# A change to a kernel

A Trainium2 kernel in raw Bass. Each change is traced through the code before it is run; then its result is given, and at the end why.

## The inputs

The reference program's inputs, by name, type and shape:

~~~text
L0_attn_x: float32 [8, 512, 128]
L0_attn_W_qkv: float32 [128, 384]
L0_attn_b_qkv: float32 [384]
L0_attn_W_out: float32 [128, 128]
L0_attn_b_out: float32 [128]
L0_ffn_gate_w: float32 [8, 128]
L0_ffn_w1: float32 [8, 512, 128]
L0_ffn_w2: float32 [8, 128, 512]
L0_ffn_w3: float32 [8, 512, 128]
L0_c: float32 [8, 128]
L0_wmod: float32 [128, 768]
~~~

## The kernel

This version passes the check below. Parts that the changes do not touch are left out, as marked.

~~~python
import concourse.bass as bass
from concourse import mybir
from contextlib import ExitStack
F32 = mybir.dt.float32
F32R = mybir.dt.float32r
BF16 = mybir.dt.bfloat16
I32, U32 = mybir.dt.int32, mybir.dt.uint32
ALU = mybir.AluOpType
ACT = mybir.ActivationFunctionType
AX = mybir.AxisListType
NB, L, D = 8, 512, 128
H, DK = 16, 8
T = NB * L
TB = L // 128
NT = T // 128
G, HG = 4, 4
E, FF = 8, 512
FB = FF // 128
NS = 2 * NT + E
SLOTS = NS * 128
EPS = 1e-5
SA, CA, GA, SB_, CB, GB = range(6)
BIG = 1e30
S_ROW = HG * DK
CONSTS, CONST_COLS = {}, 0
for _name, _cols in (("wout", D), ("gate_T", E), ("number", 128), ("before", 128), ("multiple", NT), ("partition", 1),
                     ("spare_row", NS), ("rank", NT * E)):
    CONSTS[_name] = (CONST_COLS, _cols)
    CONST_COLS += _cols
def clamp_gate(nc, dve, step, gate, sign, mag):
    step(nc.vector.tensor_scalar(sign, gate, 0.0, 2.0, ALU.is_ge, ALU.mult))
    step(nc.vector.tensor_scalar(mag, gate, -1.0, None, ALU.mult))
    step(nc.vector.tensor_tensor(mag, mag, gate, ALU.max))
    step(nc.vector.tensor_scalar(mag, mag, 0.25, None, ALU.max))
    step(nc.vector.scalar_tensor_tensor(gate, sign, -1.0, mag, ALU.add, ALU.mult))
def newton_rstd(nc, step, root, var, half):
    step(nc.vector.reciprocal(root, root))
    step(nc.vector.tensor_tensor(half, root, root, ALU.mult))
    step(nc.vector.tensor_tensor(half, half, var, ALU.mult))
    step(nc.vector.tensor_scalar(half, half, -0.5, 1.5, ALU.mult, ALU.add))
    step(nc.vector.tensor_tensor(root, root, half, ALU.mult))
def qkv_phase(nc, io, keep):
    ctx = ExitStack()
    with ctx:
        sb = lambda n, s, d=F32: ctx.enter_context(nc.sbuf_tensor("a_" + n, s, d))
        sem = lambda n: ctx.enter_context(nc.semaphore("a_" + n))
        ps = [ctx.enter_context(nc.psum_tensor(f"a_ps{i}", [128, 512], F32)) for i in range(8)]
        trans_ps, q_ps, k_ps, v_ps = ps[0:2], ps[2:4], ps[4:6], ps[6:8]
        mod, ident = keep["mod"], keep["ident"]
        csil = sb("csil", [128, NB])
        q_hi, q_lo, k_hi, k_lo = (keep[n] for n in ("q_hi", "q_lo", "k_hi", "k_lo"))
# ... lines 52 to 58 stand in the diff
        wqkv, wmod = sb("wqkv", [128, 3 * D]), sb("wmod", [128, 6 * D])
# ... lines 60 to 70 stand in the diff
        set_in, zeroed = sem("set_in"), sem("zeroed")
        one_rows = sb("one_rows", [128, 1])
        block = ctx.enter_context(nc.Block())
        @block.gpsimd
        def _(pool):
            v_aug = keep["v_aug"]
            pool.dma_start(keep["head_mask"][:], io["head_mask"]).then_inc(set_in, 16)
            pool.dma_start(one_rows[:], io["one_rows"]).then_inc(set_in, 16)
            nc.gpsimd.memset(keep["q_own"][:].bitcast(F32), 0.0)
            nc.gpsimd.memset(keep["q_pack"][:].bitcast(F32), 0.0)
            for part, value in ((slice(0, DK), 0.0), (slice(DK, 2 * DK), 1.0), (slice(2 * DK, 32), 0.0)):
                nc.gpsimd.memset(v_aug[:, :, :, :, part].rearrange("p a t j d -> p (a t j) d"), value)
            nc.gpsimd.memset(keep["k_pack"][:], 0.0).then_inc(zeroed, 1)
            pool.wait_ge(set_in, 32)
# ... lines 85 to 108 stand in the diff
                act.wait_ge(trans_done, b + 1)
                if not first:
                    act.wait_ge(v_done, b - 1)
                nc.scalar.activation(hT[:, par, :], trans_ps[par][:], ACT.Identity,
                                     bias=mod[:, SA, bass.ds(b, 1)], scale=mod[:, CA, bass.ds(b, 1)]).then_inc(hT_done, 1)
                cols = bass.ds(b * L, L)
                act.wait_ge(q_done, b + 1)
                nc.scalar.activation(q_hi[:, cols].bitcast(F32R), q_ps[par][:], ACT.Identity,
                                     bias=bias_qk[:, 0:1]).then_inc(hi_done, 1)
# ... lines 118 to 128 stand in the diff
            def step(ins):
# ... lines 130 to 185 stand in the diff
            for part in range(6):
                last = nc.tensor.matmul(ps[7][:, part * NB:(part + 1) * NB], wmod[:, part * D:(part + 1) * D],
                                        csil[:], start=True, stop=True)
            last.then_inc(mod_done, 1)
            pe.wait_ge(w_in, 64)
            pe.wait_ge(mod_copied, 1)
            def transpose_batch(b, par, first):
                pe.wait_ge(norm_done, b + 1)
                if not first:
                    pe.wait_ge(hT_done, b - 1)
                for t in range(TB):
                    last = nc.tensor.transpose(trans_ps[par][:, t * 128:(t + 1) * 128],
                                               norm[:, par, t, :], ident[:])
                last.then_inc(trans_done, 1)
            def project_batch(b, par, first):
                pe.wait_ge(hT_done, b + 1)
                if not first:
                    pe.wait_ge(lo_done, b - 1)
                nc.tensor.matmul(q_ps[par][:], wqkv[:, 0:D], hT[:, par, :], start=True, stop=True).then_inc(q_done, 1)
                nc.tensor.matmul(k_ps[par][:], wqkv[:, D:2 * D], hT[:, par, :], start=True, stop=True).then_inc(k_done, 1)
                for t in range(TB):
                    last = nc.tensor.matmul(v_ps[par][:, t * D:(t + 1) * D], hT[:, par, t * 128:(t + 1) * 128],
                                            wqkv[:, 2 * D:3 * D], start=True, stop=True)
                last.then_inc(v_done, 1)
            for first in (True,):
                transpose_batch(0, 0, first)
                transpose_batch(1, 1, first)
                project_batch(0, 0, first)
                project_batch(1, 1, first)
            with pe.Fori(1, NB // 2) as pair:
                for par in range(2):
                    transpose_batch(pair * 2 + par, par, False)
                for par in range(2):
                    project_batch(pair * 2 + par, par, False)
FILLS = [f for a in (0, 2) for f in (
    [(a, 3, 0)], [(a, 2, 0), (a, 0, 384)],
    [(a + 1, 3, 0)], [(a + 1, 2, 0), (a + 1, 0, 384)],
    [(a, 1, 0), (a + 1, 1, 256)])]
NF = len(FILLS)
KEY_COLS = {0: (0, 512), 1: (512, 384), 3: (896, 128)}
PAIR = 2560
SLOT_ORDER = "s0 t s1 f2 w0 f1 w1 f2 w2 w3 f2 s2 f1 s3 f2".split()
OWN_AT = (1, 3, 5, 7)
def attention_phase(nc, io, keep):
    ctx = ExitStack()
    with ctx:
        sb = lambda n, s, d=F32: ctx.enter_context(nc.sbuf_tensor("b_" + n, s, d))
        sem = lambda n: ctx.enter_context(nc.semaphore("b_" + n))
        pb = lambda n, w: ctx.enter_context(nc.psum_tensor("b_" + n, [128, w], F32))
        q_hi, q_lo, k_hi, k_lo = (keep[n] for n in ("q_hi", "q_lo", "k_hi", "k_lo"))
        q_bf, k_bf, v_all, ident = keep["q_bf"], keep["k_bf"], keep["v_all"], keep["ident"]
        q_own, q_pack, k_pack, v_aug = keep["q_own"], keep["q_pack"], keep["k_pack"], keep["v_aug"]
        head_mask, sums, den = keep["head_mask"], io["sums"], keep["den"]
        den_in, den_done, recip_out = sem("den_in"), sem("den_done"), sem("recip_out")
        k_own = sb("k_own", [128, 2, HG, L], F32R)
        probs = sb("probs", [128, 2, 2, PAIR])
        out_T = sb("out_T", [128, 2, L])
        neg_max = sb("neg_max", [HG, 2, L])
        row_max = sb("row_max", [128, 2, TB, HG])
        above_f = sb("above_f", [128, 128])
        ident_bf, above = sb("ident_bf", [128, 128], BF16), sb("above", [128, 128], BF16)
        ab_ps, c_ps, o_ps = pb("ab_ps", 2048), pb("c_ps", 512), pb("o_ps", 512)
        max_ps = [pb("max_ps0", 512), pb("max_ps1", 512)]
        const_in, const_cast, waited = sem("const_in"), sem("const_cast"), sem("waited")
        k_in = [sem(f"k_in{i}") for i in range(2)]
        q_in = [sem(f"q_in{i}") for i in range(2)]
        sums_out = [sem(f"sums_out{i}") for i in range(2)]
        q_own_done, fill_done, red_done = sem("q_own_done"), sem("fill_done"), sem("red_done")
        max_T_done, neg_done = sem("max_T_done"), sem("neg_done")
        own_pool, own_act = sem("own_pool"), sem("own_act")
        ab_done, c_done, exp_ab, exp_c = sem("ab_done"), sem("c_done"), sem("exp_ab"), sem("exp_c")
        masked, v_done, pv_done, o_copied = sem("masked"), sem("v_done"), sem("pv_done"), sem("o_copied")
        block = ctx.enter_context(nc.Block())
        U = NB * G
        PRO_FILLS = 2 * NF
        def batches(eng, slot):
            for g in range(G):
                slot(0, g, g)
            with eng.Fori(1, NB - 1) as b:
                for g in range(G):
                    slot(b, g, b * G + g)
            for g in range(G):
                slot(NB - 1, g, (NB - 1) * G + g)
        def ahead(u, n):
            return not isinstance(u, int) or u + n < U
        def first(u, n):
            return isinstance(u, int) and u < n
        def where(b, g, n):
            return b + (g + n) // G, (g + n) % G
# ... lines 275 to 283 left out
        def _(sp):
            sp.dma_start(above_f[:], io["above"]).then_inc(const_in, 16)
            def load(b, g):
                par, src, cols = g % 2, slice(S_ROW * g, S_ROW * (g + 1)), bass.ds(b * L, L)
                for slot, piece in ((1, k_hi), (2, k_lo), (3, k_hi)):
                    sp.dma_start(k_pack[S_ROW * slot:S_ROW * (slot + 1), par, :], piece[src, cols]).then_inc(k_in[par], 16)
                for slot, piece in ((1, q_hi), (2, q_hi), (3, q_lo)):
                    sp.dma_start(q_pack[S_ROW * slot:S_ROW * (slot + 1), par, :].bitcast(F32), piece[src, cols])\
# ... lines 292 to 294 left out
            def send_sums(b, g, u):
                sp.dma_start(sums[bass.ds(u * 128, 128), :], out_T[:, g % 2, :]).then_inc(sums_out[g % 2], 16)
# ... lines 297 to 323 left out
        def _(dve):
# ... lines 325 to 327 left out
            def own_head(b, g, j):
                rows = slice(S_ROW * g, S_ROW * (g + 1))
                nc.vector.tensor_scalar(q_own[rows, g, j, :], q_bf[rows, bass.ds(b * L, L)],
                                        head_mask[rows, j:j + 1], None, ALU.mult).then_inc(q_own_done, 1)
# ... lines 332 to 360 left out
        def _(pe):
            pe.wait_ge(const_cast, 2)
            def fill(bv, gv, v, f):
# ... lines 364 to 370 left out
                for j, i, c in FILLS[f]:
                    nc.tensor.matmul(bank[:, c:c + 128 * (i + 1)], q_own[:, gv, j, i * 128:(i + 1) * 128],
                                     k_bf[:, bass.ds(bv * L, 128 * (i + 1))], start=True, stop=False)
# ... lines 374 to 381 left out
            def scores(b, g, u, j):
                par, pair = g % 2, u * 2 + j // 2
# ... lines 384 to 390 left out
                for kt, (c, n) in KEY_COLS.items():
                    at = 1024 * (j % 2) + c
                    last = nc.tensor.matmul(ab_ps[:, at:at + n], k_own[:, par, j, kt * 128:(kt + 1) * 128],
                                            q_pack[:, par, L - n:L], start=True, stop=True)
                last.then_inc(ab_done, 1)
                if j % 2 == 0 and not (first(u, 1) and j == 0):
                    pe.wait_ge(exp_c, pair)
# ... lines 398 to 401 left out
            def weigh(u, par, kt):
                if kt == 0:
                    pe.wait_ge(masked, u * 10 + 10)
                    pe.wait_ge(v_done, u + 1)
                    if not first(u, 1):
                        pe.wait_ge(o_copied, u)
                for j in range(HG):
# ... lines 409 to 412 left out
                    last = nc.tensor.matmul(o_ps[32 * j:32 * j + 32, L - n:L], v_aug[:, par, kt, j, :],
# ... lines 414 to 442 left out
        def _(act):
            scale = DK ** -0.5
            def negate_max(v, par, bank):
                act.wait_ge(max_T_done, v + 1)
                nc.scalar.activation(neg_max[:, par, :].bitcast(F32R), max_ps[bank][0:HG, :], ACT.Copy,
                                     scale=-1.0).then_inc(neg_done, 1)
            def own_keys(b, g, u):
                act.wait_ge(k_in[g % 2], uses(b, g) * 48)
                for j in (2, 3):
                    nc.scalar.activation(k_own[:, g % 2, j, :], k_pack[:, g % 2, :], ACT.Copy,
                                         scale=head_mask[:, j:j + 1]).then_inc(own_act, 1)
            def augment(b, g, u):
                if not first(u, 2):
                    act.wait_ge(pv_done, u - 1)
                nc.scalar.activation(v_aug[:, g % 2, :, :, 0:DK],
                                     v_all[:, bass.ds(b * TB, TB), S_ROW * g:S_ROW * (g + 1)]
                                     .rearrange("p t (j d) -> p t j d", d=DK), ACT.Copy).then_inc(v_done, 1)
            def exps(b, g, u, pair):
                par = g % 2
                if pair == 0 and not first(u, 2):
                    act.wait_ge(pv_done, u - 1)
                for j in (0, 1):
                    act.wait_ge(ab_done, u * HG + 2 * pair + j + 1)
                    nc.scalar.activation(probs[:, par, pair, 1024 * j:1024 * (j + 1)], ab_ps[:, 1024 * j:1024 * (j + 1)],
                                         ACT.Exp, scale=scale).then_inc(exp_ab, 1)
                act.wait_ge(c_done, u * 2 + pair + 1)
                nc.scalar.activation(probs[:, par, pair, 2048:PAIR], c_ps[:], ACT.Exp, scale=scale).then_inc(exp_c, 1)
            def copy_sums(b, g, u):
# ... lines 471 to 473 left out
                nc.scalar.activation(out_T[:, g % 2, :], o_ps[:], ACT.Copy).then_inc(o_copied, 1)
# ... lines 475 to 491 left out
        def _(pool):
            def own_keys(b, g):
                pool.wait_ge(k_in[g % 2], uses(b, g) * 48)
                for j in (0, 1):
                    nc.gpsimd.tensor_tensor(k_own[:, g % 2, j, :], k_pack[:, g % 2, :],
                                            head_mask[:, j:j + 1].broadcast_to([128, L]), ALU.mult).then_inc(own_pool, 1)
# ... lines 498 to 501 left out
            def mask(b, g, u, pair):
                for j in (0, 1):
                    p = probs[:, g % 2, pair, 1024 * j:1024 * (j + 1)]
                    pool.wait_ge(exp_ab, u * HG + 2 * pair + j + 1)
# ... lines 506 to 508 left out
                pool.wait_ge(exp_c, u * 2 + pair + 1)
                pool.sem_inc(waited, 1)
                causal(probs[:, g % 2, pair, 2048:PAIR].rearrange("p (s n) -> p s n", s=2)[:, :, 0:128], 2)
# ... lines 512 to 520 left out
def route_phase(nc, io, keep):
    ctx = ExitStack()
    with ctx:
        sb = lambda n, s, d=F32: ctx.enter_context(nc.sbuf_tensor("c_" + n, s, d))
        sem = lambda n: ctx.enter_context(nc.semaphore("c_" + n))
        ps = [ctx.enter_context(nc.psum_tensor(f"c_ps{i}", [128, 512], F32)) for i in range(8)]
# ... lines 527 to 530 left out
        attn = sb("attn", [128, 2, L])
# ... lines 532 to 538 left out
        stats, mean_var = sb("stats", [128, 2, TB, 6]), sb("mean_var", [128, NT, 2])
        var, root, half = sb("var", [128, NT]), sb("root", [128, NT]), sb("half", [128, NT])
        norm, hT = sb("norm", [128, 2, TB, D]), sb("hT", [128, 2, L])
# ... lines 542 to 544 left out
        number_bf, before, ones = sb("number_bf", [128, 128], BF16), sb("before", [128, 128], BF16), sb("ones", [128, 128], BF16)
# ... lines 546 to 556 left out
        x_in = [sem(f"x_in{i}") for i in range(2)]
# ... lines 558 to 563 left out
        stats_done, aggr_done = sem("stats_done"), sem("aggr_done")
        chain, var_done, root_done = sem("dve_chain"), sem("var_done"), sem("root_done")
        h_done, trans_done = sem("h_done"), sem("trans_done")
        h_out = sem("h_out")
        hT_done, gate_done, logits_done = sem("hT_done"), sem("gate_done"), sem("logits_done")
        hi_done, lo_done = sem("hi_done"), sem("lo_done")
# ... lines 570 to 579 left out
        def weight_piece(piece):
            half_of, kind = slice(E // 2 * (piece // 4), E // 2 * (piece // 4 + 1)), piece % 4
# ... lines 582 to 584 left out
        def raw_piece(piece):
            half_of, kind = slice(E // 2 * (piece // 4), E // 2 * (piece // 4 + 1)), piece % 4
# ... lines 587 to 591 left out
        lanes = [a.bitcast(BF16).rearrange("p (t n) -> p t n", n=128)
                 for a in (flat4(norm), wout_ga[:].rearrange("p b c -> p (b c)"), ga_bias[:].rearrange("p b c -> p (b c)"), hT[:].rearrange("p a c -> p (a c)"))]
        @block.sync
        def _(sp):
            heads = sums.rearrange("(h r) n -> h r n", r=32)
            late = slice(H * EARLY, NB * H)
            def load_x(i):
                sp.dma_start(x1[:, NT // 2 * i:NT // 2 * (i + 1), :], io["x"][:, NT // 2 * i:NT // 2 * (i + 1), :]).then_inc(x_in[i], 16)
            def load_pv(b):
                sp.dma_start(pv[:, L * b:L * (b + 1)], heads[H * b:H * (b + 1), 0:DK, :]).then_inc(sums_in[b], 16)
            def load_recip(b):
                sp.dma_start(recip[:, L * b:L * (b + 1)],
                             recips[H * b:H * (b + 1), None, :].broadcast_to([H, DK, L])).then_inc(sums_in[b], 16)
# ... lines 605 to 627 left out
        def _(act):
            act.dma_start(consts[:], io["consts"]).then_inc(w_in, 16)
            act.dma_start(bias_out[:], io["bias_out"].partition_broadcast(128)).then_inc(w_in, 16)
            for part in range(3):
                act.wait_ge(parts_ps_done, part + 2)
                for i in range(2):
                    nc.scalar.activation(parts[:, part, 4 * i:4 * i + 4, :].rearrange("p b c -> p (b c)"), ps[2 + 2 * part + i][:],
                                         ACT.Copy).then_inc(parts_done, 1)
            def copy_hT(b):
                act.wait_ge(trans_done, b + 1)
                if b >= 2:
                    act.wait_ge(gate_done, b - 1)
                nc.scalar.activation(hT[:, b % 2, :], trans_ps[b % 2][:], ACT.Copy).then_inc(hT_done, 1)
            def copy_logits(b):
                act.wait_ge(gate_done, b + 1)
                nc.scalar.activation(logits[:, TB * b:TB * (b + 1), :].rearrange("p t e -> p (t e)"),
                                     gate_ps[b % 2][:, 0:TB * E], ACT.Copy).then_inc(logits_done, 1)
            def high_parts(piece):
                parts_of = weight_piece(piece)
                act.wait_ge(raw_in[piece], 16 * len(parts_of))
                for hi, lo in parts_of:
                    last = nc.scalar.activation(hi, lo.bitcast(F32), ACT.Copy)
                last.then_inc(hi_done, 1)
            def square_root(i):
                act.wait_ge(var_done, i + 1)
                nc.scalar.activation(root[:, NT // 2 * i:NT // 2 * (i + 1)], var[:, NT // 2 * i:NT // 2 * (i + 1)],
                                     ACT.Sqrt).then_inc(root_done, 1)
            square_root(0)
            for b in range(NB):
                if b == 2:
                    square_root(1)
# ... lines 659 to 666 left out
            for k in range(2):
                act.wait_ge(hot_done, k + 1)
                nc.scalar.activation(hot[k][:, :, 1, :], hot[k][:, :, 2, :], ACT.Copy, scale=partition).then_inc(by_part_done, 1)
        @block.gpsimd
        def _(pool):
# ... lines 672 to 674 left out
            def normalize_attention(b):
# ... lines 676 to 678 left out
                cols = slice(L * b, L * (b + 1))
                nc.gpsimd.tensor_tensor(attn[:, b % 2, :], pv[:, cols], recip[:, cols], ALU.mult).then_inc(attn_done, 1)
            def add_bias(b):
                pool.wait_ge(x_in[b // 4], 16)
                tiles = slice(TB * b, TB * (b + 1))
                nc.gpsimd.tensor_tensor(x1[:, tiles, :], x1[:, tiles, :],
                                        ga_bias[:, b:b + 1, :].broadcast_to([128, TB, D]), ALU.add).then_inc(biased, 1)
# ... lines 686 to 691 left out
            for piece in range(8):
                pool.wait_ge(hi_done, piece + 1)
                for hi, lo in weight_piece(piece):
                    nc.gpsimd.tensor_tensor(lo, lo.bitcast(F32), hi.bitcast(F32), ALU.subtract).then_inc(lo_done, 1)
            for k in range(2):
                pool.wait_ge(hot_done, k + 1)
                nc.gpsimd.tensor_tensor(hot[k][:, :, 0, :], hot[k][:, :, 2, :],
                                        number_bf[:, NT * k:NT * (k + 1), None].broadcast_to([128, NT, NS]),
                                        ALU.mult).then_inc(by_place_done, 1)
        @block.tensor
        def _(pe):
            for n, part in enumerate((GA, SB_, CB, GB)):
                for b in range(NB):
                    last = nc.tensor.matmul(ps[2 * n + b // 4][:, b % 4 * D:(b % 4 + 1) * D],
                                            mod[:, part, b:b + 1].broadcast_to([128, 128]), ident[:], start=True, stop=True)
# ... lines 707 to 710 left out
            def project(b, par, first):
# ... lines 712 to 714 left out
                for t in range(TB):
                    last = nc.tensor.matmul(proj_ps[par][:, t * D:(t + 1) * D], attn[:, par, t * 128:(t + 1) * 128],
                                            wout_ga[:, bass.ds(b, 1), :].rearrange("p a c -> p (a c)"),
                                            start=True, stop=True)
                last.then_inc(proj_done, 1)
            def transpose_batch(b, par, first):
# ... lines 721 to 726 left out
                last.then_inc(trans_done, 1)
# ... lines 728 to 735 left out
            def pairs(stages):
# ... lines 737 to 739 left out
                with pe.Fori(1, NB // 2) as pair:
                    for stage in stages:
                        for par in range(2):
                            stage(pair * 2 + par, par, False)
# ... lines 744 to 762 left out
        def _(dve):
            n = [0]
            def step(ins):
                n[0] += 1
                ins.then_inc(chain, 1)
                dve.wait_ge(chain, n[0])
            dve.wait_ge(w_in, W_IN)
            dve.wait_ge(parts_ps_done, 1)
            for factor, product, done in ((wout, wout_ga, wout_ga_done), (bias_out[:], ga_bias, ga_bias_done)):
                for i in range(2):
                    nc.vector.tensor_tensor(product[:, 4 * i:4 * i + 4, :], ps[i][:].rearrange("p (b c) -> p b c", c=D),
                                            factor[:, None, :].broadcast_to([128, 4, D]), ALU.mult).then_inc(done, 1)
            late = slice(H * EARLY, NB * H)
# ... lines 776 to 779 left out
            def residual(b):
                tiles = slice(TB * b, TB * (b + 1))
                dve.wait_ge(proj_done, b + 1)
                dve.wait_ge(biased, b + 1)
                nc.vector.tensor_tensor(x1[:, tiles, :], proj_ps[b % 2][:].rearrange("p (t c) -> p t c", c=D),
                                        x1[:, tiles, :], ALU.add).then_inc(x1_done, 1)
                dve.wait_ge(x1_done, b + 1)
                for t in range(TB):
                    last = nc.vector.bn_stats(stats[:, b % 2, t, :], x1[:, TB * b + t, :])
                last.then_inc(stats_done, 1)
                dve.wait_ge(stats_done, b + 1)
                for t in range(TB):
                    last = nc.vector.bn_aggr(mean_var[:, TB * b + t, :], stats[:, b % 2, t, :])
                last.then_inc(aggr_done, 1)
            def variance(i):
                half_of = slice(NT // 2 * i, NT // 2 * (i + 1))
                dve.wait_ge(aggr_done, NB // 2 * (i + 1))
                nc.vector.tensor_scalar(var[:, half_of], mean_var[:, half_of, 1], EPS, None, ALU.add).then_inc(var_done, 1)
            def inverse_root(i):
                half_of = slice(NT // 2 * i, NT // 2 * (i + 1))
                dve.wait_ge(root_done, i + 1)
                newton_rstd(nc, step, root[:, half_of], var[:, half_of], half[:, half_of])
            def second_norm(b):
                for t in range(TB):
                    at = TB * b + t
                    last = nc.vector.scalar_tensor_tensor(norm[:, b % 2, t, :], x1[:, at, :], mean_var[:, at, 0:1],
                                                          parts[:, P_CB, b, :], ALU.subtract, ALU.mult)
                step(last)
                for t in range(TB):
                    at = TB * b + t
                    last = nc.vector.scalar_tensor_tensor(h[:, at, :], norm[:, b % 2, t, :], root[:, at:at + 1],
                                                          parts[:, P_SB, b, :], ALU.mult, ALU.add)
# ... lines 812 to 816 left out
            inverse_root(0)
# ... lines 818 to 826 left out
            inverse_root(1)
# ... lines 828 to 830 left out
            wide = lambda a: a[:, :, None].broadcast_to([128, NT, E])
            tt, ts = nc.vector.tensor_tensor, nc.vector.tensor_scalar
            def first_of(hot, values, m):
                step(nc.vector.reduce_max(m, values, AX.X))
                step(tt(tmp[:], values, wide(m), ALU.is_equal))
                step(tt(tmp[:], tmp[:], rank, ALU.mult))
# ... lines 837 to 839 left out
            step(nc.vector.scalar_tensor_tensor(tmp2[:], one_hot[0][:], -3e38, logits[:], ALU.mult, ALU.add))
            first_of(one_hot[1][:], tmp2[:], top[1][:])
            chosen3 = chosen[:].rearrange("p (t e) -> p t e", e=E)
            nc.vector.tensor_tensor(chosen3, one_hot[0][:], one_hot[1][:], ALU.add).then_inc(chosen_done, 1)
            step(tt(diff[0][:], logits[:], wide(top[0]), ALU.subtract))
            nc.vector.engine_nop().then_inc(diff_done, 1)
            step(tt(diff[1][:], logits[:], wide(top[1]), ALU.subtract))
            step(ts(diff[1][:], diff[1][:], 0.0, None, ALU.min))
            nc.vector.engine_nop().then_inc(diff_done, 1)
# ... lines 849 to 852 left out
            at = 0
            for k in range(5):
                step(tt(tiles_of(1 - at, 0), tiles_of(at, 0), tiles_of(at, 1 << k), ALU.add))
                at = 1 - at
            counts = scan[at][:, PAD + NT - 1, :]
            by_tile = cmp[:, 0:E * NT].rearrange("p (e t) -> p e t", t=NT)
            step(tt(by_tile, counts[:, :, None].broadcast_to([128, E, NT]), multiple[:, None, :].broadcast_to([128, E, NT]), ALU.is_gt))
            step(nc.vector.reduce_sum(base[0][:, E:2 * E], by_tile, AX.X))
            for k in range(3):
                step(tt(base[(k + 1) % 2][:, E:2 * E], base[k % 2][:, E:2 * E], base[k % 2][:, E - (1 << k):2 * E - (1 << k)], ALU.add))
            first_tile = base[1][:, E - 1:2 * E - 1]
            place = scan[1 - at][:, PAD:PAD + NT, :]
            step(tt(place, slot_ps[:, 0:NT * E].rearrange("p (t e) -> p t e", e=E), tiles_of(at, 1), ALU.add))
            step(nc.vector.scalar_tensor_tensor(place, first_tile[:, None, :].broadcast_to([128, NT, E]), 128.0, place, ALU.mult, ALU.add))
            for k in range(2):
                step(tt(tmp[:], one_hot[k][:], place, ALU.mult))
# ... lines 869 to 874 left out
            def lane_one_hot(i):
                nc.vector.tensor_tensor(lanes[i], number_bf[:, None, :].broadcast_to([128, 16, 128]),
                                        lane_bf[:, 16 * i:16 * i + 16, None].broadcast_to([128, 16, 128]),
                                        ALU.is_equal).then_inc(lanes_done, 1)
            def tile_one_hot(k):
                nc.vector.tensor_tensor(hot[k][:, :, 2, :], number_bf[:, None, 0:NS].broadcast_to([128, NT, NS]),
                                        tile_bf[:, NT * k:NT * (k + 1), None].broadcast_to([128, NT, NS]),
# ... lines 882 to 890 left out
            step(tt(e_cmp, number[0:1, 0:NS, None].broadcast_to([1, NS, E]), first_tile[0:1, None, :].broadcast_to([1, NS, E]), ALU.is_ge))
            step(nc.vector.reduce_sum(ident_row[0:1, :], e_cmp, AX.X))
            step(ts(keep["expert_of"][:], ident_row[0:1, :], -1.0, None, ALU.add))
# ... lines 894 to 896 left out
            step(nc.vector.scalar_tensor_tensor(ident_row[:], place_no, 128.0, part_no, ALU.mult, ALU.add))
            step(ts(place_no, ident_row[:], float(T), -float(T), ALU.is_ge, ALU.mult))
            step(tt(keep["src"][:], ident_row[:], place_no, ALU.add))
            step(ts(used, used, -1.0, 1.0, ALU.mult, ALU.add))
            step(tt(used, used, spare_row[:], ALU.mult))
            step(tt(keep["dst"][:], ident_row[:], used, ALU.add))
def expert_phase(nc, io, keep, out):
    ctx = ExitStack()
    with ctx:
        sb = lambda n, s, d=F32: ctx.enter_context(nc.sbuf_tensor("d_" + n, s, d))
        sem = lambda n: ctx.enter_context(nc.semaphore("d_" + n))
        ps = [ctx.enter_context(nc.psum_tensor(f"d_ps{i}", [128, 512], F32)) for i in range(8)]
# ... lines 909 to 943 left out
        def tiles(eng, step):
            for n in range(BODY):
                step(Tile(0, n))
            with eng.Fori(1, NS // BODY - 1) as body:
# ... lines 948 to 966 left out
        def _(pool):
            def gather(i):
                nc.gpsimd.tensor_copy(src_now[:, i.place:i.place + 1], src[:, bass.ds(i.n, 1)]).then_inc(src_set, 1)
                pool.wait_ge(src_set, i.n + 1)
                pool.sem_inc(waited, 1)
                pool.indirect_dma_start(h[:, i.place, :], None, io["h_rows"],
                                        bass.IndirectOffsetOnAxis(ap=src_now[:, i.place:i.place + 1], axis=0)).then_inc(h_in[i.place], 16)
            def scatter(i):
                if i.past(RING):
                    pool.wait_ge(y_out[i.place], i.turn * 16)
                nc.gpsimd.tensor_copy(dst_now[:, i.place:i.place + 1], dst[:, bass.ds(i.n, 1)]).then_inc(dst_set, 1)
# ... lines 978 to 980 left out
                pool.indirect_dma_start(io["y_rows"], bass.IndirectOffsetOnAxis(ap=dst_now[:, i.place:i.place + 1], axis=0),
# ... lines 982 to 984 left out
            def step(i):
                if (i + RING).exists():
                    pool.wait_ge(hT_done, i.n + 1)
                    gather(i + RING)
                if (i + -3).exists():
                    scatter(i + -3)
            tiles(pool, step)
            for d in (-2, -1, 0):
                scatter(last_tile + d)
            for b in range(NB):
                pool.wait_ge(sum_done, b + 1)
                now = y_both[:, 0, TB * b:TB * (b + 1), :]
                nc.gpsimd.tensor_tensor(now, now, parts[:, P_GB, b:b + 1, :].broadcast_to([128, TB, D]), ALU.mult).then_inc(gated, 1)
        @block.tensor
        def _(pe):
# ... lines 1000 to 1004 left out
            def up(i, e):
# ... lines 1006 to 1008 left out
                weights = lambda w: w[:, bass.ds(e, 1), :].rearrange("p a n -> p (a n)")
# ... lines 1010 to 1021 left out
            def down(i, e):
# ... lines 1023 to 1025 left out
                for fb in range(FB):
                    both = w2[fb][:, bass.ds(e, 1), :].rearrange("p a n -> p (a n)")
                    high = w2[fb][:, bass.ds(e, 1), 0:D].rearrange("p a n -> p (a n)")
# ... lines 1029 to 1034 left out
            def expert(i):
                return pe.value_load(expert_of[0:1, bass.ds(i.n, 1)], min_val=0, max_val=E - 1)
            transpose_h(Tile(0, 0))
            known = {}
            def step(i):
                if i.step == 0:
                    known.clear()
                    known[0] = expert(i)
                if (i + 1).exists():
                    transpose_h(i + 1)
                up(i, known[i.step])
                if (i + -2).exists():
                    behind = known[i.step - 2] if i.step >= 2 else expert(i + -2)
                if (i + -1).exists():
                    transpose_g(i + -1)
                if i.step + 1 < BODY:
                    known[i.step + 1] = expert(i + 1)
                if (i + -2).exists():
                    down(i + -2, behind)
            tiles(pe, step)
# ... lines 1055 to 1058 left out
        def _(act):
            def high_h(i):
# ... lines 1061 to 1063 left out
                nc.scalar.activation(h_hi[:, i.par, :], hT_ps[:, 0:128], ACT.Copy).then_inc(h_hi_done, 1)
# ... lines 1065 to 1069 left out
            def high_g(i):
# ... lines 1071 to 1073 left out
                nc.scalar.activation(g_hi[:, i.par, :, :].rearrange("p a c -> p (a c)"), gT_ps[:], ACT.Copy).then_inc(g_hi_done, 1)
            def low_y(i):
# ... lines 1076 to 1078 left out
                nc.scalar.activation(y_low[:, i.par, :], y_ps[i.par][:, D:2 * D], ACT.Copy).then_inc(y_low_done, 1)
            high_h(Tile(0, 0))
            def step(i):
                if (i + 1).exists():
                    high_h(i + 1)
                gate(i)
                if (i + -1).exists():
                    high_g(i + -1)
                if (i + -2).exists():
                    low_y(i + -2)
            tiles(act, step)
# ... lines 1090 to 1093 left out
            for b in range(NB):
                if b % 2 == 0:
                    act.wait_ge(both_in[b // 2], 32)
                for t in range(TB * b, TB * (b + 1)):
                    last = nc.scalar.activation(y_both[:, 0, t, :], y_both[:, 0, t, :], ACT.Copy, scale=route_w[:, 0, t:t + 1])
                last.then_inc(first_done, 1)
        @block.vector
        def _(dve):
            def low_h(i):
# ... lines 1103 to 1105 left out
                nc.vector.tensor_tensor(h_lo[:, i.par, :], hT_ps[:, 0:128], h_hi[:, i.par, :].bitcast(F32),
                                        ALU.subtract).then_inc(h_lo_done, 1)
            def multiply(i):
# ... lines 1109 to 1112 left out
                nc.vector.tensor_tensor(g[:, i.par, :], silu[:, i.par, :], up_ps[i.par][:], ALU.mult).then_inc(g_done, 1)
            def low_g(i):
# ... lines 1115 to 1117 left out
                nc.vector.tensor_tensor(g_lo[:, i.par, :, :].rearrange("p a c -> p (a c)"), gT_ps[:],
                                        g_hi[:, i.par, :, :].rearrange("p a c -> p (a c)").bitcast(F32),
                                        ALU.subtract).then_inc(g_lo_done, 1)
            def add_y(i):
# ... lines 1122 to 1124 left out
                nc.vector.tensor_tensor(y[:, i.place, :], y_ps[i.par][:, 0:D], y_low[:, i.par, :], ALU.add).then_inc(y_done, 1)
            low_h(Tile(0, 0))
            def step(i):
                if (i + 1).exists():
                    low_h(i + 1)
                multiply(i)
                if (i + -1).exists():
                    low_g(i + -1)
                if (i + -2).exists():
                    add_y(i + -2)
            tiles(dve, step)
# ... lines 1136 to 1140 left out
            wide = lambda a: a[:, :, None].broadcast_to([128, NT, E])
            tt, ts = nc.vector.tensor_tensor, nc.vector.tensor_scalar
            n = [0]
            def step(ins):
                n[0] += 1
                ins.then_inc(chain, 1)
                dve.wait_ge(chain, n[0])
            step(nc.vector.scalar_tensor_tensor(tmp2[:], logits[:], -1.0, logits[:], ALU.mult, ALU.max))
            for i in range(2):
                step(tt(tmp[:], tmp2[:], wide(top[i]), ALU.max))
                step(nc.vector.reciprocal(tmp[:], tmp[:]))
                step(nc.vector.scalar_tensor_tensor(tmp[:], diff[i][:], -1.0, tmp[:], ALU.mult, ALU.mult))
# ... lines 1153 to 1155 left out
                step(ts(tmp[:], tmp[:], -1.0, 1.0, ALU.mult, ALU.add))
                step(tt(tmp[:], tmp[:], expd[i][:], ALU.mult))
# ... lines 1158 to 1160 left out
            def weigh(b):
                dve.wait_ge(first_done, b + 1)
                for t in range(TB * b, TB * (b + 1)):
                    last = nc.vector.scalar_tensor_tensor(y_both[:, 0, t, :], y_both[:, 1, t, :], route_w[:, 1, t:t + 1],
                                                          y_both[:, 0, t, :], ALU.mult, ALU.add)
                last.then_inc(sum_done, 1)
            def residual(b):
                dve.wait_ge(gated, b + 1)
                now = slice(TB * b, TB * (b + 1))
                nc.vector.tensor_tensor(x1[:, now, :], x1[:, now, :], y_both[:, 0, now, :], ALU.add).then_inc(out_done, 1)
# ... lines 1171 to 1175 left out
def build(nc, io, out):
    io["sums"] = nc.dram_tensor("sums", (NB * G * 128, L), F32, kind="Internal").ap()
    io["recips"] = nc.dram_tensor("recips", (NB * H, L), F32, kind="Internal").ap()
# ... lines 1179 to 1181 left out
    with ctx:
        sb = lambda n, s, d=F32: ctx.enter_context(nc.sbuf_tensor(n, s, d))
        keep = dict(mod=sb("mod", [128, 6, NB]), ident=sb("ident", [128, 128]), den=sb("den", [128, L]))
        with ExitStack() as attn:
            ab = lambda n, s, d=F32: attn.enter_context(nc.sbuf_tensor(n, s, d))
            for n in ("q_hi", "q_lo", "k_hi", "k_lo"):
                keep[n] = ab(n, [128, T])
            keep["q_bf"], keep["k_bf"] = ab("q_bf", [128, T], BF16), ab("k_bf", [128, T], BF16)
            keep["v_all"] = ab("v_all", [128, NT, D])
            keep["q_own"] = ab("q_own", [128, G, HG, L], BF16)
            keep["q_pack"] = ab("q_pack", [128, 2, L], F32R)
            keep["k_pack"] = ab("k_pack", [128, 2, L])
# ... lines 1194 to 1201 left out
        keep.update(x1=sb("x1", [128, NT, D]), parts=sb("parts", [128, 3, NB, D]),
                    w13_hi=[sb(f"w{w}_hi", [128, E, FF], F32R) for w in (1, 3)], w13_lo=[sb(f"w{w}_lo", [128, E, FF], F32R) for w in (1, 3)],
                    w2=[sb(f"w2_{fb}", [128, E, 2 * D], F32R) for fb in range(FB)],
                    src=sb("src", [128, NS], U32), dst=sb("dst", [128, NS], U32), expert_of=sb("expert_of", [1, NS], I32),
                    route_w=sb("route_w", [128, 2, NT]))
        keep.update(logits=sb("logits", [128, NT, E]), tmp=sb("tmp", [128, NT, E]), tmp2=sb("tmp2", [128, NT, E]), pick=sb("pick", [128, NT]))
# ... lines 1208 to 1213 left out
def layouts(inputs):
# ... lines 1215 to 1218 left out
    arrays = {
        "x": np.ascontiguousarray(a["L0_attn_x"]).reshape(T, D),
        "c_T": np.ascontiguousarray(a["L0_c"].T),
        "wmod": a["L0_wmod"],
        "wqkv": a["L0_attn_W_qkv"],
        "bias_qk": np.ascontiguousarray(a["L0_attn_b_qkv"][0:2 * D].reshape(2, D).T),
        "bias_v": np.ascontiguousarray(a["L0_attn_b_qkv"][2 * D:3 * D]),
# ... lines 1226 to 1246 left out
def kernel(**inputs):
# ... lines 1248 to 1252 left out
    io = {n: nc.dram_tensor("in_" + n, v.shape, mybir.dt.from_np(v.dtype), kind="ExternalInput").ap() for n, v in arrays.items()}
# ... lines 1254 to 1257 left out
    return r.results[0]["out_x"].reshape(NB, L, D)
~~~

## The check

Each version is built for the chip and then run in the instruction-level simulator with its race detector on. The run must end, and the outputs must be finite and agree with the reference within bounds. A version can fail by a data race, a semaphore race, a deadlock, NaN or inf, wrong values, a read of memory that it has not written, or a refusal by the build. The simulator fills memory that was never written with NaN and refuses most reads of bytes that still belong to an earlier tile.

## Change 1, to the kernel above

~~~diff
--- before.py
+++ after.py
@@ -52,7 +52,7 @@
         q_bf, k_bf, v_all = keep["q_bf"], keep["k_bf"], keep["v_all"]
         x = sb("x", [128, NT, D])
         norm = sb("norm", [128, 2, TB, D])
-        stats = sb("stats", [128, TB, 6])
+        stats = sb("stats", [128, 2 * TB, 6])
         mean_var = sb("mean_var", [128, NT, 2])
         var, root, half = sb("var", [128, NT]), sb("root", [128, NT]), sb("half", [128, NT])
         hT = sb("hT", [128, 2, L])
@@ -60,11 +60,12 @@
         c_T = sb("c_T", [128, NB])
         bias_qk, bias_v = sb("bias_qk", [128, 2]), sb("bias_v", [128, D])
         sign, mag = sb("sign", [128, NB]), sb("mag", [128, NB])
-        x_in = [sem(f"x_in{b}") for b in range(2)]
+        x_in = [sem(f"x_in{i}") for i in range(NB // 2)]
         w_in, c_in = sem("w_in"), sem("c_in")
         silu_done, mod_done, mod_copied = sem("silu_done"), sem("mod_done"), sem("mod_copied")
         chain = sem("dve_chain")
-        stats_done, root_done, norm_done = sem("stats_done"), sem("root_done"), sem("norm_done")
+        stats_done, var_done, root_done, norm_done = sem("stats_done"), sem("var_done"), sem("root_done"), sem("norm_done")
+        aggr_done = sem("aggr_done")
         trans_done, hT_done = sem("trans_done"), sem("hT_done")
         q_done, k_done, v_done = sem("q_done"), sem("k_done"), sem("v_done")
         hi_done, lo_done = sem("hi_done"), sem("lo_done")
@@ -85,24 +86,29 @@
             pool.wait_ge(zeroed, 1)
             nc.gpsimd.tensor_scalar(keep["k_pack"][:].rearrange("p a n -> p (a n)"),
                                     keep["k_pack"][:].rearrange("p a n -> p (a n)"), one_rows[:], None, ALU.add)
+            with pool.Fori(0, NB) as b:
+                pool.wait_ge(hi_done, b * 2 + 1)
+                nc.gpsimd.tensor_copy(q_bf[:, bass.ds(b * L, L)], q_hi[:, bass.ds(b * L, L)])
         @block.sync
         def _(sp):
-            sp.dma_start(c_T[:], io["c_T"]).then_inc(c_in, 16)
-            sp.dma_start(wmod[:], io["wmod"]).then_inc(c_in, 16)
-            for half_ in range(2):
-                for b in range(4 * half_, 4 * half_ + 4):
-                    sp.dma_start(x[:, TB * b:TB * b + TB, :], io["x"][:, TB * b:TB * b + TB, :]).then_inc(x_in[half_], 16)
-            sp.wait_ge(x_in[1], 64)
+            for i in range(NB // 2):
+                tiles = slice(2 * TB * i, 2 * TB * (i + 1))
+                sp.dma_start(x[:, tiles, :], io["x"][:, tiles, :]).then_inc(x_in[i], 16)
         @block.scalar
         def _(act):
+            act.dma_start(c_T[:], io["c_T"]).then_inc(c_in, 16)
+            act.dma_start(wmod[:], io["wmod"]).then_inc(c_in, 16)
             act.dma_start(wqkv[:], io["wqkv"]).then_inc(w_in, 16)
             act.dma_start(bias_qk[:], io["bias_qk"]).then_inc(w_in, 16)
             act.dma_start(bias_v[:], io["bias_v"].partition_broadcast(128)).then_inc(w_in, 16)
             act.dma_start(ident[:], io["ident"]).then_inc(w_in, 16)
             act.wait_ge(c_in, 32)
             nc.scalar.activation(csil[:], c_T[:], ACT.Silu).then_inc(silu_done, 1)
-            act.wait_ge(stats_done, 1)
-            nc.scalar.activation(root[:], var[:], ACT.Sqrt).then_inc(root_done, 1)
+            def square_root(i):
+                tiles = slice(2 * TB * i, 2 * TB * (i + 1))
+                act.wait_ge(var_done, i + 1)
+                nc.scalar.activation(root[:, tiles], var[:, tiles], ACT.Sqrt).then_inc(root_done, 1)
+            square_root(0)
             act.wait_ge(mod_copied, 1)
             act.wait_ge(w_in, 64)
             def batch(b, par, first):
@@ -118,11 +124,12 @@
                 act.wait_ge(k_done, b + 1)
                 nc.scalar.activation(k_hi[:, cols].bitcast(F32R), k_ps[par][:], ACT.Identity,
                                      bias=bias_qk[:, 1:2]).then_inc(hi_done, 1)
-            batch(0, 0, True)
-            batch(1, 1, True)
-            with act.Fori(1, NB // 2) as pair:
-                for par in range(2):
-                    batch(pair * 2 + par, par, False)
+                act.wait_ge(hi_done, 2 * b + 2)
+                nc.scalar.activation(k_bf[:, cols], k_hi[:, cols], ACT.Copy)
+            for b in range(NB):
+                if b % 2 == 0 and b + 2 < NB:
+                    square_root(b // 2 + 1)
+                batch(b, b % 2, b < 2)
         @block.vector
         def _(dve):
             n = [0]
@@ -130,56 +137,66 @@
                 n[0] += 1
                 ins.then_inc(chain, 1)
                 dve.wait_ge(chain, n[0])
-            for b in range(NB):
-                dve.wait_ge(x_in[b // 4], 64)
+            def statistics(i):
+                tiles = slice(2 * TB * i, 2 * TB * (i + 1))
+                dve.wait_ge(x_in[i], 16)
+                if i:
+                    dve.wait_ge(aggr_done, i)
+                for t in range(2 * TB):
+                    last = nc.vector.bn_stats(stats[:, t, :], x[:, 2 * TB * i + t, :])
+                last.then_inc(stats_done, 1)
+                dve.wait_ge(stats_done, i + 1)
+                for t in range(2 * TB):
+                    last = nc.vector.bn_aggr(mean_var[:, 2 * TB * i + t, :], stats[:, t, :])
+                last.then_inc(aggr_done, 1)
+                dve.wait_ge(aggr_done, i + 1)
+                nc.vector.tensor_scalar(var[:, tiles], mean_var[:, tiles, 1], EPS, None, ALU.add).then_inc(var_done, 1)
+            def inverse_root(i):
+                tiles = slice(2 * TB * i, 2 * TB * (i + 1))
+                dve.wait_ge(root_done, i + 1)
+                newton_rstd(nc, step, root[:, tiles], var[:, tiles], half[:, tiles])
+            def normalize(b):
+                if b >= 2:
+                    dve.wait_ge(trans_done, b - 1)
                 for t in range(TB):
-                    last = nc.vector.bn_stats(stats[:, t, :], x[:, TB * b + t, :])
-                step(last)
-                for t in range(TB):
-                    last = nc.vector.bn_aggr(mean_var[:, TB * b + t, :], stats[:, t, :])
-                step(last)
-            step(nc.vector.tensor_scalar(var[:], mean_var[:, :, 1], EPS, None, ALU.add))
-            nc.vector.engine_nop().then_inc(stats_done, 1)
+                    at = b * TB + t
+                    last = nc.vector.tensor_scalar(norm[:, b % 2, t, :], x[:, at, :], mean_var[:, at, 0:1], root[:, at:at + 1],
+                                                   ALU.subtract, ALU.mult)
+                last.then_inc(norm_done, 1)
+            def batch(b):
+                par, cols = b % 2, slice(b * L, (b + 1) * L)
+                dve.wait_ge(hi_done, 2 * b + 1)
+                nc.vector.scalar_tensor_tensor(q_lo[:, cols].bitcast(F32R), q_ps[par][:], bias_qk[:, 0:1],
+                                               q_hi[:, cols], ALU.add, ALU.subtract)
+                dve.wait_ge(hi_done, 2 * b + 2)
+                nc.vector.scalar_tensor_tensor(k_lo[:, cols].bitcast(F32R), k_ps[par][:], bias_qk[:, 1:2],
+                                               k_hi[:, cols], ALU.add, ALU.subtract)
+                dve.wait_ge(v_done, b + 1)
+                nc.vector.tensor_tensor(v_all[:, TB * b:TB * (b + 1), :],
+                                        v_ps[par][:].rearrange("p (t c) -> p t c", c=D),
+                                        bias_v[:, None, :].broadcast_to([128, TB, D]), ALU.add).then_inc(lo_done, 1)
+            statistics(0)
             dve.wait_ge(mod_done, 1)
             step(nc.vector.tensor_copy(mod[:].rearrange("p a b -> p (a b)"), ps[7][:, 0:6 * NB]))
             step(nc.vector.tensor_scalar(mod[:, CA, :], mod[:, CA, :], 1.0, None, ALU.add))
+            nc.vector.engine_nop().then_inc(mod_copied, 1)
+            inverse_root(0)
+            normalize(0)
+            normalize(1)
             step(nc.vector.tensor_scalar(mod[:, CB, :], mod[:, CB, :], 1.0, None, ALU.add))
             clamp_gate(nc, dve, step, mod[:, GA, :], sign[:], mag[:])
             clamp_gate(nc, dve, step, mod[:, GB, :], sign[:], mag[:])
-            nc.vector.engine_nop().then_inc(mod_copied, 1)
-            dve.wait_ge(root_done, 1)
-            newton_rstd(nc, step, root[:], var[:], half[:])
             dve.wait_ge(w_in, 64)
-            def normalize(b, par):
-                for t in range(TB):
-                    tile = bass.ds(b * TB + t, 1)
-                    last = nc.vector.tensor_scalar(norm[:, par, t, :], x[:, tile, :].rearrange("p a c -> p (a c)"),
-                                                   mean_var[:, tile, 0], root[:, tile], ALU.subtract, ALU.mult)
-                last.then_inc(norm_done, 1)
-            def batch(b, par):
-                cols = bass.ds(b * L, L)
-                dve.wait_ge(hi_done, 2 * b + 1)
-                nc.vector.scalar_tensor_tensor(q_lo[:, cols].bitcast(F32R), q_ps[par][:], bias_qk[:, 0:1],
-                                               q_hi[:, cols], ALU.add, ALU.subtract)
-                nc.vector.tensor_copy(q_bf[:, cols], q_hi[:, cols])
-                dve.wait_ge(hi_done, 2 * b + 2)
-                nc.vector.scalar_tensor_tensor(k_lo[:, cols].bitcast(F32R), k_ps[par][:], bias_qk[:, 1:2],
-                                               k_hi[:, cols], ALU.add, ALU.subtract)
-                nc.vector.tensor_copy(k_bf[:, cols], k_hi[:, cols])
-                dve.wait_ge(v_done, b + 1)
-                nc.vector.tensor_tensor(v_all[:, bass.ds(b * TB, TB), :],
-                                        v_ps[par][:].rearrange("p (t c) -> p t c", c=D),
-                                        bias_v[:, None, :].broadcast_to([128, TB, D]), ALU.add).then_inc(lo_done, 1)
-            for par in range(2):
-                normalize(par, par)
-            with dve.Fori(0, NB // 2 - 1) as pair:
-                for par in range(2):
-                    dve.wait_ge(trans_done, pair * 2 + par + 1)
-                    normalize(pair * 2 + 2 + par, par)
-                for par in range(2):
-                    batch(pair * 2 + par, par)
-            for par in range(2):
-                batch(NB - 2 + par, par)
+            for b in range(0, NB, 2):
+                if b + 2 < NB:
+                    statistics(b // 2 + 1)
+                batch(b)
+                if b + 2 < NB:
+                    inverse_root(b // 2 + 1)
+                    normalize(b + 2)
+                batch(b + 1)
+                if b + 2 < NB:
+                    normalize(b + 3)
         @block.tensor
         def _(pe):
             pe.wait_ge(silu_done, 1)
~~~

### Trace

1. The diff, in order.
- `stats` grows to [128, 8, 6].
- `x_in` becomes four semaphores; `var_done` and `aggr_done` are new.
- Pool gains a loop that copies `q_hi` to `q_bf`, waiting on `hi_done`.
- SP loads `x` in four DMAs of 8 tiles; its `wait_ge(x_in[1], 64)` goes; `c_T` and `wmod` move to the ACT queue.
- ACT: `square_root(i)` per pair of batches; a new `k_hi` to `k_bf` copy; its loop is unrolled.
- DVE: `statistics`, `inverse_root`, `normalize`, `batch` are interleaved; `mod_copied` moves earlier; the loop is unrolled.

2. Input DMAs. `x_in[i]` gets one DMA each and `dve.wait_ge(x_in[i], 16)` is its full count; i = 0..3 are all waited. `c_in` has two DMAs and a wait for 32, `w_in` four and a wait for 64. All are totals. The removed SP wait leaves nothing unwaited, since DVE waits on all four. PE reads `wmod` after `silu_done`, which follows `act.wait_ge(c_in, 32)`.

3. Reuse of `stats`. Could `bn_stats` of pair i overwrite what `bn_aggr` of pair i−1 still reads? `dve.wait_ge(aggr_done, i)` closes it. `bn_aggr` follows `wait_ge(stats_done, i + 1)`, and the `var` write follows `wait_ge(aggr_done, i + 1)`. Indices: t runs 0..7; for i = 3 tiles 24..31 of NT = 32. In bounds.

4. `var` and `root`. ACT reads `var[:, tiles]` after `var_done ≥ i+1` and writes `root[:, tiles]`; DVE reads it after `root_done ≥ i+1`. `newton_rstd` steps every instruction through `chain`, so `normalize` reads a finished `root`. The DVE code is now unrolled, so the Python count `n[0]` matches `chain` at each step. `normalize(2)` and `normalize(3)` read tiles 8..15, after `inverse_root(1)`; `normalize(6)`, `normalize(7)` read 24..31, after `inverse_root(3)`.

5. Earlier `mod_copied`. It now follows the stepped copy from `ps[7]` and the stepped `mod[:, CA, :]` add. ACT's batch reads only `mod[:, SA, ...]` and `mod[:, CA, ...]`. The later DVE writes touch CB, GA and GB, columns 32..39, 16..23 and 40..47, against ACT's 0..15: disjoint bytes of SBUF. PE overwrites `ps[7]` as `v_ps[1]` only after `pe.wait_ge(mod_copied, 1)`, and the copy out of `ps[7]` was waited on `chain` before the increment.

6. Reuse of `norm`. `normalize(b)` for b ≥ 2 waits `trans_done ≥ b−1`, meaning the transposes of batch b−2, same parity, are complete. b = 2 needs 1, b = 7 needs 6. `norm_done` rises in the order 0, 1, 2, ..., 7, matching `pe.wait_ge(norm_done, b + 1)`.

7. Progress, first trips. DVE: `statistics(0)`, wait `mod_done` (PE, after `silu_done`), `mod_copied`, `inverse_root(0)`. ACT: silu, `square_root(0)`, wait `mod_copied`, `square_root(1)` which needs `var_done ≥ 2`. DVE reaches `statistics(1)` after `normalize(0)`, `normalize(1)` and `w_in`, none of which needs an ACT batch. ACT batch 0 then needs `trans_done ≥ 1`, which PE gives after `norm_done ≥ 1`. PE projects 0 after `hT_done ≥ 1`, ACT gives `hi_done` 1 and 2, DVE `batch(0)` runs. ACT batch 1 and PE project 1 follow, so `v_done` = 2.

8. Progress, middle and last. ACT `square_root(2)` needs `statistics(2)`, which sits after DVE `batch(1)` and `normalize(3)`; `batch(1)` needs `hi_done ≥ 4`, given by ACT batch 1 before that wait, and `normalize(3)` needs `trans_done ≥ 2`. PE transposes 2 and 3 after `norm_done` 3, 4 and `hT_done` 1, 2, then projects 2 after `hT_done ≥ 3` and `lo_done ≥ 1`. DVE `batch(2)` needs ACT batch 2, which follows `square_root(2)`. No cycle. For b = 6 both engines skip statistics and root: ACT calls roots 1, 2, 3 at b = 0, 2, 4, and `var_done` ends at 4. Pool's last wait is 15 of 16.

9. PSUM banks. Does ACT share a bank with DVE at once? DVE reads `q_ps[par]` after `hi_done ≥ 2b+1`, `k_ps[par]` after `2b+2`, each after ACT's read completed. ACT's next read of that bank follows `q_done ≥ b+3`, which follows PE's `lo_done ≥ b+1`. `lo_done` sits on DVE's last instruction of the batch, a later instruction in a strict FIFO queue. The removed `tensor_copy` lines carried no waits or increments. The new ACT copy reads SBUF only.

10. The new ACT copy. It reads `k_hi[:, cols]`, written by the preceding ACT instruction. Is this same-engine read ordered? `act.wait_ge(hi_done, 2 * b + 2)` waits on the writer's own increment. `hi_done` has ACT as its only incrementer. DVE reads the same `k_hi` bytes meanwhile, read beside read in SBUF. The output is bf16 in SBUF with `ACT.Copy`, legal for ScalarE. With `b` now a Python integer, `bass.ds(b * L, L)` and `bass.ds(b, 1)` are static slices.

11. The new Pool copy. `pool.wait_ge(hi_done, b * 2 + 1)` is met by ACT's `q_hi` write of batch b: 1, 3, ..., 15. Both operands are SBUF, columns up to 4096 = T. `q_bf` is written by Pool alone. The preceding Pool instruction touches `k_pack`, different bytes. DVE `scalar_tensor_tensor` takes one tensor from PSUM and one from SBUF; where a DVE and a GpSimd instruction do contend for the shared port, the Trainium skill, "SBUF — State Buffer", states that one of them blocks, which is a delay only.

12. Readers of `q_bf` and `k_bf`. They are in `attention_phase`: DVE `own_head` reads `q_bf`, PE `fill` reads `k_bf`. Neither new copy carries an increment, so the order rests on the end of `nc.Block()`. Step 9 noted the removed copies had no increment, but `lo_done` followed them on DVE; did anything wait for its last values? PE's highest wait is `lo_done ≥ 6` at b = 7, so batches 6 and 7 were never covered by a wait in this phase, and the semaphore is local to it. The block's own closing code is not printed. On the printed lines, `keep["k_pack"]` add on Pool also ends without an increment and is consumed in the next block, so the cross-phase order is of a kind the phase structure already carries; no printed line shows a new gap.

13. Values. Statistics, epsilon, root and Newton step are per tile column and unchanged in arithmetic. `q_bf` and `k_bf` are still bf16 roundings of `q_hi` and `k_hi`; they feed `fill`, the row-maximum estimate. Space grows by 96 bytes a partition and four semaphores net.

14. Weighing. No deadlock, unwritten read or unordered pair follows from the printed lines. The riskiest new accesses are the ACT read of `k_hi` right after its write, closed by `act.wait_ge(hi_done, 2 * b + 2)`, and the Pool read of `q_hi`, closed by `pool.wait_ge(hi_done, b * 2 + 1)`. Remaining doubt lies in the block-end order of step 12. The version is expected to pass.

Verdict before the run: it passes the check (chance of passing: 80 in 100).

### Result

The version passed the check.

## Why change 1 passed

A near version failed with a data race:

~~~text
PsumBankConflict: PSUM bank conflict (core 0): DVE READ(a_ps4) and the earlier Activation READ(a_ps4) both use PSUM bank 4, partitions 0-31, and nothing orders them: the earlier instruction is Activation instruction #13 and engine DVE is only synchronized with Activation instructions through #12.
Prior Instruction I-114 : ACT Activation out=[dt.bfloat16@k_bf_set:[[4096, 128], [1, 512]]] in=[dt.float32@a_ps4_set:[[512, 128], [1, 512]], dt.float32@a_bias_qk_set+1:[[2, 128], [1, 1]], 1, 0] func=ActivationFunctionType.Identity  update:S[a_k_bf_done]++1
[cut]
~~~

From that version to this one:

~~~diff
--- before.py
+++ after.py
@@ -66,5 +66,5 @@
         chain = sem("dve_chain")
         stats_done, var_done, root_done, norm_done = sem("stats_done"), sem("var_done"), sem("root_done"), sem("norm_done")
-        aggr_done, k_bf_done = sem("aggr_done"), sem("k_bf_done")
+        aggr_done = sem("aggr_done")
         trans_done, hT_done = sem("trans_done"), sem("hT_done")
         q_done, k_done, v_done = sem("q_done"), sem("k_done"), sem("v_done")
@@ -125,5 +125,6 @@
                 nc.scalar.activation(k_hi[:, cols].bitcast(F32R), k_ps[par][:], ACT.Identity,
                                      bias=bias_qk[:, 1:2]).then_inc(hi_done, 1)
-                nc.scalar.activation(k_bf[:, cols], k_ps[par][:], ACT.Identity, bias=bias_qk[:, 1:2]).then_inc(k_bf_done, 1)
+                act.wait_ge(hi_done, 2 * b + 2)
+                nc.scalar.activation(k_bf[:, cols], k_hi[:, cols], ACT.Copy)
             for b in range(NB):
                 if b % 2 == 0 and b + 2 < NB:
@@ -218,5 +219,4 @@
                 if not first:
                     pe.wait_ge(lo_done, b - 1)
-                    pe.wait_ge(k_bf_done, b - 1)
                 nc.tensor.matmul(q_ps[par][:], wqkv[:, 0:D], hT[:, par, :], start=True, stop=True).then_inc(q_done, 1)
                 nc.tensor.matmul(k_ps[par][:], wqkv[:, D:2 * D], hT[:, par, :], start=True, stop=True).then_inc(k_done, 1)
~~~

The place most likely to break is the `k_bf` copy that the change moves to ACT, beside DVE's read of `k_ps[par]`. DVE's `k_lo` instruction waits only for `dve.wait_ge(hi_done, 2 * b + 2)`, the increment on ACT's `k_hi` activation. Any later ACT read of `k_ps[par]` in that batch is outside that wait.

The near version had such a read: `nc.scalar.activation(k_bf[:, cols], k_ps[par][:], ...)`. The message names it as I-114, writing `k_bf` from `a_ps4`, which is `k_ps[0]`. It is Activation instruction #13, and DVE is synchronized only through #12. The DVE reader is likely the `k_lo` instruction. `k_bf_done` was waited on by PE in `project_batch`, and the message shows nothing ordering DVE after that read.

The rule comes from the message and agrees with the Trainium skill, "PSUM — Partial Sum Buffer": two engines on one bank and quadrant at once collide, even when both only read.

This version reads `k_hi[:, cols]` in SBUF instead, so ACT's last access to the bank is the one `hi_done` covers. `act.wait_ge(hi_done, 2 * b + 2)` orders the copy after ACT's own write of `k_hi`. Behaviour on the chip: not run.

The trace in hindsight. The forecast was right. Steps 9 and 10 decided it: DVE reads `k_ps[par]` after `hi_done ≥ 2b+2`, "The new ACT copy reads SBUF only", and ACT's wait covers its own `k_hi` write.

Step 5's count "against ACT's 0..15" holds: ACT's batch reads columns 0..15 of `mod` (SA 0..7, CA 8..15). Step 13's counts also hold: 4 × 6 × 4 = 96 bytes, and two more `x_in` plus `var_done` and `aggr_done` make four.

Step 12 rested on the unprinted end of `nc.Block()`. The pass settles that doubt for the simulator only.

To carry over. When a copy moves to another engine and a PSUM bank has readers on both ACT and DVE, check that the wait of the second reader covers the first engine's last access to that bank, reads included. A same-engine read of a value just written needs a wait that covers the write, or an explicit drain.
